# Range guard on the attention scores and feature magnitudes, with a runtime-selected general GAT path behind it

A Trainium2 kernel in raw Bass, reviewed for correctness before it was run.

## The reference

~~~python
import numpy as np
import jax
import jax.numpy as jnp
def _softmax(x, axis=-1):
    return jax.nn.softmax(x, axis=axis)
def _gelu(x):
    return jax.nn.gelu(x, approximate=True)
def _silu(x):
    return jax.nn.silu(x)
def _sigmoid(x):
    return jax.nn.sigmoid(x)
def _layernorm(x, axis=-1, eps=1e-05):
    m = jnp.mean(x, axis=axis, keepdims=True)
    v = jnp.var(x, axis=axis, keepdims=True)
    return (x - m) / jnp.sqrt(v + eps)
def _scatter_add(tgt, idx, src, axis=0):
    return tgt.at[idx].add(src)
def _segment_sum(src, seg, n):
    return jax.ops.segment_sum(src, seg, n)
kernel_name = 'mk_adj_resnorm_d1_adj_r2_7fc5fe'
def setup_inputs(seed: int=0):
    np.random.seed(seed)
    _w = jnp.asarray
    def _rec_inputs():
        import jax
        import jax.numpy as jnp
        _gk = jax.random.key(seed)
        x = -9.806e-05 + 1 * jax.random.normal(jax.random.fold_in(_gk, 1), (8192, 64), jnp.float32)
        _a = jax.random.bernoulli(jax.random.fold_in(_gk, 2), 0.000244141, (8192, 8192))
        _a = jnp.logical_or(_a, jnp.swapaxes(_a, -1, -2))
        _a = jnp.logical_or(_a, jnp.eye(8192, dtype=bool))
        adj = _a.astype(jnp.int32)
        return (x, adj)
    x, adj = _rec_inputs()
    def _L0_gnn_setup():
        import jax, jax.numpy as jnp
        import numpy as np
        N = 4096
        F_IN = 64
        F_OUT = 64
        NEG_SLOPE = 0.01
        MASK_FILL = -1000000000000.0
        key = jax.random.key(seed)
        k1, k2, k3, k4 = jax.random.split(key, 4)
        x = jax.random.normal(k1, (N, F_IN), dtype=jnp.float32)
        adj_matrix = jax.random.randint(k2, (N, N), 0, 2, dtype=jnp.int32)
        W = jax.random.normal(k3, (F_IN, F_OUT), dtype=jnp.float32) * (1.0 / np.sqrt(F_IN))
        a = jax.random.normal(k4, (2 * F_IN, 1), dtype=jnp.float32) * (1.0 / np.sqrt(2 * F_IN))
        return {'x': x, 'adj_matrix': adj_matrix, 'W': W, 'a': a}
    _L0_gnn_all = _L0_gnn_setup()
    _L0_gnn_in = {k: v for k, v in _L0_gnn_all.items() if k in ('W', 'a')}
    del _L0_gnn_all
    return {'x': x, 'adj': adj, 'L0_gnn_W': _L0_gnn_in['W'], 'L0_gnn_a': _L0_gnn_in['a']}
def reference(x, adj, L0_gnn_W, L0_gnn_a):
    import jax
    import jax.numpy as jnp
    def _L0_gnn_ref(x, adj_matrix, W, a):
        import jax, jax.numpy as jnp
        import numpy as np
        N = 4096
        F_IN = 64
        F_OUT = 64
        NEG_SLOPE = 0.01
        MASK_FILL = -1000000000000.0
        h = x @ W
        a1 = a[:F_OUT, 0]
        a2 = a[F_OUT:, 0]
        f1 = h @ a1
        f2 = h @ a2
        e = jax.nn.leaky_relu(f1[:, None] + f2[None, :], NEG_SLOPE)
        e = jnp.where(adj_matrix > 0, e, MASK_FILL)
        attention = jax.nn.softmax(e, axis=1)
        h_prime = attention @ h
        return jax.nn.elu(h_prime)
    x = _layernorm(x + _L0_gnn_ref(x, adj, L0_gnn_W, L0_gnn_a), axis=-1)
    return x
_drawn_inputs = setup_inputs
def setup_inputs(seed=0):
    import zlib
    import numpy as np
    out = dict(_drawn_inputs(seed))
    spreads = {}
    factors = {}
    for name, (base, spread) in spreads.items():
        noise = np.random.default_rng([zlib.crc32(name.encode()), seed]).standard_normal(out[name].shape)
        drawn = base * np.exp(spread * noise) if base else spread * noise
        out[name] = jnp.asarray(drawn.astype(out[name].dtype))
    for name, factor in factors.items():
        out[name] = (out[name] * factor).astype(out[name].dtype)
    return out
~~~

## The kernel before

This version passed the check below.

~~~python
from contextlib import ExitStack
import numpy as np
import concourse.bass as bass
from concourse import mybir
P = 128
ALU = mybir.AluOpType
ACT = mybir.ActivationFunctionType
AX_X = mybir.AxisListType.X
F32, F16, BF16, I32, U32 = mybir.dt.float32, mybir.dt.float16, mybir.dt.bfloat16, mybir.dt.int32, mybir.dt.uint32
RMAX = bass.bass_isa.ReduceOp.max
SLOPE = 0.01
EPS = 1e-5
ROWS = 1024
T = ROWS // P
COLS = 1024
B = COLS // P
HALF = T // 2
SCALE = 128.0
BY_DVE, BY_ACT, BY_POOL = (0, 4), (1, 5, 6), (2, 3, 7)
def gat_layer(nc, x, adj, W, a, out):
    N, F = x.shape
    S = N // ROWS
    NB = N // P
    CH = N // COLS
    PAIRS = CH // 2
    F1 = F + 1
    GC = 2 * F1
    PER_BANK = 512 // GC
    SPANS = [(k, min(k + PER_BANK, T)) for k in range(0, T, PER_BANK)]
    AB = len(SPANS)
    STEPS = 2 * B
    assert F == 64 and N % ROWS == 0 and CH % 2 == 0 and 2 * AB + 2 == 8
    x_tiles = x.rearrange("(s t p) f -> s p t f", p=P, t=T)
    out_tiles = out.rearrange("(s t p) f -> s p t f", p=P, t=T)
    adj_halves = adj.rearrange("(s h t p) (c w) -> s c h p t w", p=P, t=HALF, h=2, w=COLS)
    with ExitStack() as ctx:
        def sb(name, shape, dt):
            return ctx.enter_context(nc.sbuf_tensor(name, shape, dt))
        def sem(name):
            return ctx.enter_context(nc.semaphore(name))
        acc = ctx.enter_context(nc.psum_tensor("acc", [P, 2 * AB, 512], F32))
        turned = ctx.enter_context(nc.psum_tensor("turned", [P, 2, ROWS], BF16))
        ring = sb("ring", [P, 4, HALF, COLS], I32)
        marks = sb("marks", [P, 2, T, COLS], BF16)
        signs = sb("signs", [P, 2, ROWS], BF16)
        pos = sb("pos", [P, 4, ROWS], BF16)
        neg = sb("neg", [P, 4, ROWS], BF16)
        f1row = sb("f1row", [P, S, T // 2, 2, P], F32)
        parts = sb("parts", [P, NB, 2, GC], F16)
        h = sb("h", [P, NB, F1], F32)
        f12 = sb("f12", [P, NB, 2], F32)
        a_in = sb("a_in", [F, 2], F32)
        ident16 = sb("ident16", [P, P], BF16)
        zeros = sb("zeros", [P, P], BF16)
        ones = sb("ones", [P, P], F32)
        eps = sb("eps", [P, 1], F32)
        ab = sb("ab", [P, 2, NB, 1], F32)
        stat = sb("stat", [P, 1], F32)
        fmax = sb("fmax", [P, 3], F32)
        hcol = sb("hcol", [P, F1], F32)
        hsum = sb("hsum", [P, 1, F1], F32)
        sums = sb("sums", [P, 2, T, F1], F32)
        xin = sb("xin", [P, T, F], F32)
        dev = sb("dev", [P, T, F], F32)
        tiny = sb("tiny", [P, 6, T, 1], F32)
        def inside(place, start, *shape):
            size = int(np.prod(shape[1:]))
            flat = place[0:shape[0]].rearrange("p t f -> p (t f)")[:, start:start + size]
            names = "abc"[:len(shape) - 1]
            split = f"p ({' '.join(names)}) -> p {' '.join(names)}"
            return flat.rearrange(split, **dict(zip(names[1:], shape[2:]))), start + size
        wa1, end = inside(xin, 0, P, 2, P)
        wt2, end = inside(xin, end, F, 2, F)
        q, end = inside(xin, end, P, 2, NB)
        wblk, end = inside(dev, 0, P, 2, F + 2)
        w_in, end = inside(dev, end, P, F)
        ident, end = inside(dev, end, P, P)
        z, end = inside(dev, end, P, 2, NB)
        wide = sums[:].rearrange("p k t f -> p (k t) f")
        alone, recip, mean, var, root, rstd = (tiny[:, i] for i in range(6))
        x_all = f1row[:, S // 2:].rearrange("p s u e w -> p (s u e w)").rearrange("p (t f) -> p t f", f=F)
        xT = parts[:, NB // 2:].rearrange("p t k c -> p (t k c)")[:, 0:NB * F * 2].bitcast(F32) \
            .rearrange("p (u w) -> p u w", w=P)
        x_loaded, w_loaded, a_loaded = sem("x_loaded"), sem("w_loaded"), sem("a_loaded")
        adj_loaded = [sem(f"adj_loaded{i}") for i in range(4)]
        marked = {e: sem(f"marked_{e}") for e in ("dve", "act", "pool")}
        consts_ready, w_placed = sem("consts_ready"), sem("w_placed")
        product_made = sem("product_made")
        product_taken = {"dve": sem("product_taken_dve"), "act": sem("product_taken_act")}
        stat_ready, fmax_ready, shift_ready = sem("stat_ready"), sem("fmax_ready"), sem("shift_ready")
        q_ready, z_ready, ab_ready = sem("q_ready"), sem("z_ready"), sem("ab_ready")
        parts_ready, hcol_ready = sem("parts_ready"), sem("hcol_ready")
        turned_done, signs_made = sem("turned_done"), sem("signs_made")
        pos_made, neg_made, main_done = sem("pos_made"), sem("neg_made"), sem("main_done")
        acc_taken, agg_ready, recip_ready = sem("acc_taken"), sem("agg_ready"), sem("recip_ready")
        xin_loaded, below_ready, exp_ready = sem("xin_loaded"), sem("below_ready"), sem("exp_ready")
        y_ready, var_ready, root_ready = sem("y_ready"), sem("var_ready"), sem("root_ready")
        rstd_ready, out_ready, out_stored = sem("rstd_ready"), sem("out_ready"), sem("out_stored")
        dve_own, act_own, pool_own = sem("dve_own"), sem("act_own"), sem("pool_own")
        var_chain, root_chain, high_taken = sem("var_chain"), sem("root_chain"), sem("high_taken")
        passed = {nc.sync: sem("passed_sync"), nc.scalar: sem("passed_scalar"), nc.vector: sem("passed_vector"),
                  nc.gpsimd: sem("passed_gpsimd"), nc.tensor: sem("passed_tensor")}
        def hold(eng, signal, value):
            eng.wait_ge(signal, value).then_inc(passed[eng], 1)
        def at(kind, k):
            return acc[:, AB * kind + k // PER_BANK, GC * (k % PER_BANK):GC * (k % PER_BANK + 1)]
        products = [("wt", 0), ("wa", 0)] + [("xt", g) for g in range(NB // 8)] \
            + [("h", g) for g in range(NB // 4)] + [("f1", g) for g in range(2 * S)] + [("hsum", 0)]
        number = {p: n for n, p in enumerate(products)}
        BANKS = 2 * AB
        def taken(eng, n):
            eng.wait_ge(product_taken["act" if n % 2 else "dve"], n // 2 + 1)
        def take_products(eng, engine, copy):
            for n, (what, g) in enumerate(products):
                if ("act" if n % 2 else "dve") != engine:
                    continue
                bank = acc[:, n % BANKS]
                eng.wait_ge(product_made, n + 1)
                if what == "wt":
                    copy(wt2[:, 0], bank[0:F, 0:F])
                    last = copy(wt2[:, 1], bank[0:F, 0:F])
                elif what == "wa":
                    for r in range(2):
                        rows = slice(F * r, F * r + F)
                        copy(wblk[rows, r, F:F + 2], bank[rows, 0:2])
                        last = copy(wa1[rows, r, :], bank[rows, 0:1].to_broadcast([F, P]))
                elif what == "xt":
                    last = copy(xT[:, 4 * g:4 * g + 4], bank.rearrange("p (u w) -> p u w", w=P))
                elif what == "h":
                    rows = bank[:, 0:4 * (F + 2)].rearrange("p (t f) -> p t f", f=F + 2)
                    copy(h[:, 4 * g:4 * g + 4, 0:F], rows[:, :, 0:F])
                    last = copy(f12[:, 4 * g:4 * g + 4, :], rows[:, :, F:F + 2])
                elif what == "f1":
                    last = copy(f1row[:, g // 2, :, g % 2, :], bank.rearrange("p (u w) -> p u w", w=P))
                else:
                    last = copy(hsum[:, 0], bank[:, 0:F1])
                last.then_inc(product_taken[engine], 1)
                yield what, g
        def edges_marked(eng, chunks):
            hold(eng, marked["dve"], chunks * len(BY_DVE))
            hold(eng, marked["act"], chunks * len(BY_ACT))
            hold(eng, marked["pool"], chunks * len(BY_POOL))
        def may_mark(eng, s, c, k):
            hold(eng, adj_loaded[2 * (c % 2) + k // HALF], (s * CH + c - c % 2) * 8 + 16)
            if not (isinstance(s, int) and s == 0 and c < 2):
                hold(eng, turned_done, (s * CH + c - 1) * B)
        def tile_of(c, k):
            return ring[:, 2 * (c % 2) + k // HALF, k % HALF], marks[:, c % 2, k]
        def over_supers(eng, one):
            one(0, 0, False)
            one(1, 1, False)
            with eng.Fori(2, S - 1) as s:
                one(s, 2, False)
            one(S - 1, 2, True)
        num, below = sums[:, 0, :, 0:F], sums[:, 1, :, 0:F]
        block = ctx.enter_context(nc.Block())
        @block.sync
        def _(sp):
            def load(s, c):
                edges_marked(sp, s * CH + c - 1)
                for half in range(2):
                    src = adj_halves[bass.ds(s, 1), c, half].rearrange("s p t w -> p (s t) w")
                    sp.dma_start(ring[:, 2 * (c % 2) + half], src).then_inc(adj_loaded[2 * (c % 2) + half], 16)
            def rows_in(s):
                hold(sp, var_ready, s)
                sp.dma_start(xin[:], x_tiles[bass.ds(s, 1)].rearrange("s p t f -> p (s t) f")).then_inc(xin_loaded, 16)
            def rows_out(s):
                hold(sp, out_ready, s + 1)
                sp.dma_start(out_tiles[bass.ds(s, 1)].rearrange("s p t f -> p (s t) f"), dev[:]).then_inc(out_stored, 16)
            sp.dma_start(x_all, x.rearrange("(t p) f -> p t f", p=P)).then_inc(x_loaded, 16)
            sp.dma_start(w_in[0:F, :], W).then_inc(w_loaded, 16)
            sp.dma_start(w_in[F:2 * F, :], W).then_inc(w_loaded, 16)
            with nc.allow_non_contiguous_dma(reason="128 numbers"):
                sp.dma_start(a_in[:, :], a.rearrange("(c f) o -> f (c o)", c=2)).then_inc(a_loaded, 16)
            for c in range(2):
                for half in range(2):
                    sp.dma_start(ring[:, 2 * c + half], adj_halves[0, c, half]).then_inc(adj_loaded[2 * c + half], 16)
            def one(s, earlier, last):
                for c in range(CH):
                    if earlier or c > 1:
                        load(s, c)
                    if c == 2 and earlier:
                        rows_in(s - 1)
                    if c == 3 and earlier == 2:
                        rows_out(s - 2)
            over_supers(sp, one)
            rows_in(S - 1)
            rows_out(S - 2)
            rows_out(S - 1)
            sp.wait_ge(out_stored, 16 * S)
        @block.gpsimd
        def _(pool):
            nc.gpsimd.memset(ident, 0.0).then_inc(pool_own, 1)
            pool.wait_ge(pool_own, 1)
            nc.gpsimd.affine_select(out=ident, in_=ident, compare_op=ALU.not_equal, fill=1.0, base=0,
                                    pattern=[[-1, P]], channel_multiplier=1).then_inc(pool_own, 1)
            pool.wait_ge(pool_own, 2)
            nc.gpsimd.tensor_copy(ident16[:], ident)
            nc.gpsimd.memset(wblk, 0.0)
            nc.gpsimd.memset(wa1, 0.0)
            nc.gpsimd.memset(ones[:], 1.0)
            nc.gpsimd.memset(eps[:], EPS)
            nc.gpsimd.memset(zeros[:].bitcast(F32), 0.0)
            nc.gpsimd.memset(h[:, :, F:F1], 1.0).then_inc(consts_ready, 1)
            def mark(s, c):
                for k in BY_POOL:
                    may_mark(pool, s, c, k)
                    src, dst = tile_of(c, k)
                    nc.gpsimd.tensor_scalar(dst, src, 0, None, ALU.is_le).then_inc(marked["pool"], 1)
            mark(0, 0)
            pool.wait_ge(stat_ready, 1)
            nc.gpsimd.partition_all_reduce(fmax[:, 0:1], stat[:], P, RMAX).then_inc(fmax_ready, 1)
            OWN = 7
            def linked(s, n, ins):
                ins.then_inc(pool_own, 1)
                hold(pool, pool_own, s * OWN + (2 + n))
            def aggregate(s):
                hold(pool, acc_taken, s * BANKS + BANKS)
                pool.wait_ge(ab_ready, 1)
                for kind in range(2):
                    last = nc.gpsimd.tensor_tensor(sums[:, kind], sums[:, kind],
                                                   ab[:, kind, bass.ds(s * T, T)].to_broadcast([P, T, F1]), ALU.mult)
                linked(s, 1, last)
                linked(s, 2, nc.gpsimd.tensor_tensor(sums[:, 0], sums[:, 0], sums[:, 1], ALU.add))
                linked(s, 3, nc.gpsimd.tensor_scalar(alone, sums[:, 0, :, F:F1], 0.0, None, ALU.is_le))
                if isinstance(s, int) and s == 0:
                    taken(pool, number[("hsum", 0)])
                linked(s, 4, nc.gpsimd.tensor_tensor(sums[:, 1], hsum[:].to_broadcast([P, T, F1]),
                                                     alone.to_broadcast([P, T, F1]), ALU.mult))
                nc.gpsimd.tensor_tensor(sums[:, 0], sums[:, 0], sums[:, 1], ALU.add).then_inc(agg_ready, 1)
            def average(s):
                hold(pool, recip_ready, s + 1)
                linked(s, 5, nc.gpsimd.tensor_tensor(num, num, recip.to_broadcast([P, T, F]), ALU.mult))
                nc.gpsimd.tensor_scalar(below, num, 0.0, None, ALU.min).then_inc(below_ready, 1)
                linked(s, 6, nc.gpsimd.tensor_scalar(num, num, 0.0, -1.0, ALU.max, ALU.add))
                hold(pool, xin_loaded, s * 16 + 16)
                linked(s, 7, nc.gpsimd.tensor_tensor(xin[:], xin[:], num, ALU.add))
            def residual(s):
                hold(pool, exp_ready, s + 1)
                nc.gpsimd.tensor_tensor(xin[:], xin[:], below, ALU.add).then_inc(y_ready, 1)
            def normed(s):
                hold(pool, rstd_ready, s + 1)
                nc.gpsimd.tensor_tensor(dev[:], dev[:], rstd.to_broadcast([P, T, F]), ALU.mult).then_inc(out_ready, 1)
            def one(s, earlier, last):
                for c in range(CH):
                    if not (last and c == CH - 1):
                        mark(s + (c + 1) // CH, (c + 1) % CH)
                    if c == 1 and earlier == 2:
                        normed(s - 2)
                    if c == 1 and earlier:
                        aggregate(s - 1)
                    if c == 3 and earlier:
                        average(s - 1)
                    if c == 5 and earlier:
                        residual(s - 1)
            over_supers(pool, one)
            normed(S - 2)
            aggregate(S - 1)
            average(S - 1)
            residual(S - 1)
            normed(S - 1)
        @block.scalar
        def _(act):
            def copy(dst, src):
                return nc.scalar.copy(dst, src)
            act.wait_ge(consts_ready, 1)
            act.wait_ge(w_loaded, 32)
            for r in range(2):
                rows = slice(F * r, F * r + F)
                last = copy(wblk[rows, r, 0:F], w_in[rows, :])
            last.then_inc(w_placed, 1)
            for _ in take_products(act, "act", copy):
                pass
            def mark(s, c, k):
                may_mark(act, s, c, k)
                src, dst = tile_of(c, k)
                nc.scalar.activation(dst, src, ACT.Relu, bias=ones[:, 0:1], scale=-1.0).then_inc(marked["act"], 1)
            for k in BY_ACT:
                mark(0, 0, k)
            act.wait_ge(shift_ready, 1)
            nc.scalar.activation(q[:, 0], f12[:, :, 1], ACT.Exp, bias=fmax[:, 1:2])
            nc.scalar.activation(q[:, 1], f12[:, :, 1], ACT.Exp, bias=fmax[:, 2:3], scale=SLOPE).then_inc(q_ready, 1)
            act.wait_ge(z_ready, 1)
            nc.scalar.activation(ab[:, :, :, 0], z, ACT.Exp).then_inc(ab_ready, 1)
            def sign(s, jb):
                n = s * NB + jb
                if not (isinstance(s, int) and s == 0 and jb < 2):
                    hold(act, pos_made, n - 1)
                row = f1row[:, bass.ds(s, 1)].rearrange("p s u e w -> p (s u e w)")
                nc.scalar.activation(signs[:, jb % 2], row, ACT.Sign, bias=f12[:, jb, 1:2]).then_inc(signs_made, 1)
            def exp_below(s):
                act.wait_ge(below_ready, s + 1)
                nc.scalar.activation(below, below, ACT.Exp).then_inc(exp_ready, 1)
            def inverse_root(s):
                act.wait_ge(var_ready, s + 1)
                nc.scalar.activation(root, var, ACT.Ln, bias=eps[:], scale=1.0 / F).then_inc(act_own, 1)
                act.wait_ge(act_own, s + 1)
                nc.scalar.activation(root, root, ACT.Exp, scale=-0.5).then_inc(root_ready, 1)
            def one(s, earlier, last):
                for c in range(CH):
                    for q_ in range(B):
                        sign(s, c * B + q_)
                        ahead = c + 1
                        if q_ in ACT_AT and not (last and ahead == CH):
                            mark(s + ahead // CH, ahead % CH, BY_ACT[ACT_AT.index(q_)])
                    if c == 4 and earlier:
                        exp_below(s - 1)
                    if c == 7 and earlier:
                        inverse_root(s - 1)
            ACT_AT = [1, 3, 5, 7][:len(BY_ACT)]
            over_supers(act, one)
            exp_below(S - 1)
            inverse_root(S - 1)
        @block.vector
        def _(dve):
            own = [0]
            def link(ins):
                own[0] += 1
                ins.then_inc(dve_own, 1)
                dve.wait_ge(dve_own, own[0])
            def copy(dst, src):
                return nc.vector.tensor_copy(dst, src)
            def mark(s, c, k):
                may_mark(dve, s, c, k)
                src, dst = tile_of(c, k)
                nc.vector.tensor_scalar(dst, src, 0, None, ALU.is_le).then_inc(marked["dve"], 1)
            take = take_products(dve, "dve", copy)
            for what, g in take:
                if what == "h" and g >= NB // 4 - 2:
                    break
            for g in (NB // 4 - 2, NB // 4 - 1):
                taken(dve, number[("h", g)])
            nc.vector.reduce_max(stat[:], f12[:, :, 1], AX_X).then_inc(stat_ready, 1)
            for what, g in take:
                if what == "f1" and g >= 2 * S - 2:
                    break
            dve.wait_ge(fmax_ready, 1)
            nc.vector.tensor_scalar(fmax[:, 1:2], fmax[:, 0:1], -1.0, None, ALU.mult)
            nc.vector.tensor_scalar(fmax[:, 2:3], fmax[:, 0:1], -SLOPE, None, ALU.mult).then_inc(shift_ready, 1)
            link(nc.vector.tensor_scalar(z[:, 0], f12[:, :, 0], fmax[:, 0:1], 1.0 - SLOPE, ALU.add, ALU.mult))
            link(nc.vector.tensor_scalar(z[:, 1], z[:, 0], -1.0, 0.0, ALU.mult, ALU.min))
            nc.vector.tensor_scalar(z[:, 0], z[:, 0], 0.0, None, ALU.min).then_inc(z_ready, 1)
            for k in BY_DVE:
                mark(0, 0, k)
            dve.wait_ge(q_ready, 1)
            for g in range(4):
                blocks = slice(16 * g, 16 * g + 16)
                if g == 2:
                    dve.wait_ge(product_made, number[("hsum", 0)])
                for kind in range(2):
                    w = q[:, kind, blocks].rearrange("p (t o) -> p t o", o=1).to_broadcast([P, 16, F1])
                    high, low = parts[:, blocks, kind, 0:F1], parts[:, blocks, kind, F1:GC]
                    link(nc.vector.scalar_tensor_tensor(wide, h[:, blocks], SCALE, w, ALU.mult, ALU.mult))
                    link(nc.vector.tensor_copy(high, wide))
                    last = nc.vector.tensor_tensor(low, wide, high, ALU.subtract)
                    if kind == 0:
                        link(last)
                last.then_inc(parts_ready, 1)
                dve.wait_ge(parts_ready, g + 1)
            nc.vector.tensor_reduce(hcol[:], h[:].rearrange("p t f -> p f t"), AX_X, ALU.add).then_inc(hcol_ready, 1)
            for _ in take:
                pass
            def step(s, jb):
                n = s * NB + jb
                dve.wait_ge(turned_done, n + 1)
                dve.wait_ge(signs_made, n + 1)
                if not (isinstance(s, int) and s == 0 and jb < 4):
                    dve.wait_ge(main_done, n - 3)
                nc.vector.tensor_tensor(pos[:, jb % 4], signs[:, jb % 2], turned[:, jb % 2], ALU.is_gt) \
                    .then_inc(pos_made, 1)
                dve.wait_ge(pos_made, n + 1)
                nc.vector.tensor_tensor(neg[:, jb % 4], pos[:, jb % 4], turned[:, jb % 2], ALU.is_equal) \
                    .then_inc(neg_made, 1)
            def take_sums(s):
                dve.wait_ge(main_done, s * NB + NB)
                banks = [(kind, b, k0, k1) for kind in range(2) for b, (k0, k1) in enumerate(SPANS)]
                for i in range(BANKS + 1):
                    if i < BANKS:
                        kind, b, k0, k1 = banks[i]
                        high = acc[:, i, 0:GC * (k1 - k0)].rearrange("p (k c) -> p k c", c=GC)[:, :, 0:F1]
                        copy(sums[:, kind, k0:k1], high).then_inc(high_taken, 1)
                    if i:
                        kind, b, k0, k1 = banks[i - 1]
                        low = acc[:, i - 1, 0:GC * (k1 - k0)].rearrange("p (k c) -> p k c", c=GC)[:, :, F1:GC]
                        dve.wait_ge(high_taken, s * BANKS + i)
                        nc.vector.tensor_tensor(sums[:, kind, k0:k1], sums[:, kind, k0:k1], low, ALU.add) \
                            .then_inc(acc_taken, 1)
            def reciprocal(s):
                dve.wait_ge(agg_ready, s + 1)
                nc.vector.reciprocal(recip, sums[:, 0, :, F:F1]).then_inc(recip_ready, 1)
            def linked(chain, value, ins):
                ins.then_inc(chain, 1)
                dve.wait_ge(chain, value)
            def variance(s):
                dve.wait_ge(y_ready, s + 1)
                linked(var_chain, s * 4 + 1, nc.vector.tensor_reduce(mean, xin[:], AX_X, ALU.add))
                linked(var_chain, s * 4 + 2, nc.vector.tensor_scalar(mean, mean, -1.0 / F, None, ALU.mult))
                if not (isinstance(s, int) and s == 0):
                    dve.wait_ge(out_stored, s * 16)
                linked(var_chain, s * 4 + 3, nc.vector.tensor_tensor(dev[:], xin[:], mean.to_broadcast([P, T, F]), ALU.add))
                linked(var_chain, s * 4 + 4, nc.vector.tensor_tensor(below, dev[:], dev[:], ALU.mult))
                nc.vector.tensor_reduce(var, below, AX_X, ALU.add).then_inc(var_ready, 1)
            def refine(s):
                dve.wait_ge(root_ready, s + 1)
                if not (isinstance(s, int) and s == 0):
                    dve.wait_ge(out_ready, s)
                linked(root_chain, s * 4 + 1, nc.vector.tensor_scalar(mean, var, 1.0 / F, EPS, ALU.mult, ALU.add))
                linked(root_chain, s * 4 + 2, nc.vector.tensor_tensor(rstd, root, root, ALU.mult))
                linked(root_chain, s * 4 + 3, nc.vector.tensor_tensor(rstd, rstd, mean, ALU.mult))
                linked(root_chain, s * 4 + 4, nc.vector.tensor_scalar(rstd, rstd, -0.5, 1.5, ALU.mult, ALU.add))
                nc.vector.tensor_tensor(rstd, rstd, root, ALU.mult).then_inc(rstd_ready, 1)
            DVE_AT = [2, 5]
            def one(s, earlier, last):
                for c in range(CH):
                    for q_ in range(B):
                        step(s, c * B + q_)
                        ahead = c + 1
                        if q_ in DVE_AT and not (last and ahead == CH):
                            mark(s + ahead // CH, ahead % CH, BY_DVE[DVE_AT.index(q_)])
                    if c == 0 and earlier == 2:
                        refine(s - 2)
                    if c == 2 and earlier:
                        reciprocal(s - 1)
                    if c == 6 and earlier:
                        variance(s - 1)
                take_sums(s)
            over_supers(dve, one)
            refine(S - 2)
            reciprocal(S - 1)
            variance(S - 1)
            refine(S - 1)
        @block.tensor
        def _(pe):
            pe.wait_ge(consts_ready, 1)
            pe.wait_ge(w_loaded, 32)
            for n, (what, g) in enumerate(products):
                bank = acc[:, n % BANKS]
                if n >= BANKS:
                    taken(pe, n - BANKS)
                if what == "wt":
                    last = nc.tensor.transpose(bank[0:F, 0:F], w_in[0:F, :], ident[0:F, 0:F])
                elif what == "wa":
                    taken(pe, number[("wt", 0)])
                    pe.wait_ge(a_loaded, 16)
                    last = nc.tensor.matmul(bank[:, 0:2], wt2.rearrange("f r k -> f (r k)"), a_in[:, :],
                                            start=True, stop=True)
                elif what == "xt":
                    pe.wait_ge(x_loaded, 16)
                    for i in range(4):
                        u = 4 * g + i
                        last = nc.tensor.transpose(bank[:, P * i:P * i + P],
                                                   x_all[:, 2 * u:2 * u + 2].rearrange("p t f -> p (t f)"), ident)
                elif what == "h":
                    taken(pe, number[("xt", g // 2)])
                    taken(pe, number[("wa", 0)])
                    pe.wait_ge(w_placed, 1)
                    for i in range(2):
                        last = nc.tensor.matmul(bank[:, 2 * (F + 2) * i:2 * (F + 2) * (i + 1)], xT[:, 2 * g + i],
                                                wblk.rearrange("p r f -> p (r f)"), start=True, stop=True)
                elif what == "f1":
                    taken(pe, number[("xt", g // 2)])
                    last = nc.tensor.matmul(bank, wa1[:, g % 2],
                                            xT[:, 4 * (g // 2):4 * (g // 2) + 4].rearrange("p u w -> p (u w)"),
                                            start=True, stop=True)
                else:
                    pe.wait_ge(hcol_ready, 1)
                    last = nc.tensor.matmul(bank[:, 0:F1], ones[:], hcol[:], start=True, stop=True)
                last.then_inc(product_made, 1)
            for n in range(len(products) - BANKS, len(products)):
                taken(pe, n)
            def turn(slot, b, place):
                for k in range(T):
                    last = nc.tensor.transpose(turned[:, place, P * k:P * k + P], marks[:, slot, k, P * b:P * b + P],
                                               ident16[:])
                last.then_inc(turned_done, 1)
            def zero(b):
                nc.tensor.matmul(acc[:, b].rearrange("p (o c) -> p o c", c=P), zeros[:],
                                 zeros[:].rearrange("p (o c) -> p o c", o=1).to_broadcast([P, 4, P]), start=True, stop=True)
            for b in range(BANKS):
                zero(b)
            edges_marked(pe, 1)
            turn(0, 0, 0)
            turn(0, 1, 1)
            def pair(s, m, last):
                pe.wait_ge(parts_ready, m + 1)
                for i in range(STEPS):
                    n = s * NB + (m * STEPS + i)
                    pe.wait_ge(neg_made, n + 1)
                    ahead = i + 2
                    if not (last and ahead >= STEPS):
                        if ahead % B == 0:
                            edges_marked(pe, s * CH + (m * 2 + (ahead // B + 1)))
                        turn(ahead // B % 2, ahead % B, i % 2)
                    for kind, edges in enumerate((pos, neg)):
                        weights = parts[:, bass.ds(m * STEPS + i, 1), kind].rearrange("p t c -> p (t c)")
                        for k in range(T):
                            ins = nc.tensor.matmul(at(kind, k), edges[:, i % 4, P * k:P * k + P], weights,
                                                   start=False, stop=True, skip_group_check=True)
                    ins.then_inc(main_done, 1)
            with pe.Fori(0, S - 1) as s:
                with pe.Fori(0, PAIRS) as m:
                    pair(s, m, False)
                for b in range(BANKS):
                    pe.wait_ge(acc_taken, s * BANKS + (b + 1))
                    zero(b)
            with pe.Fori(0, PAIRS - 1) as m:
                pair(S - 1, m, False)
            pair(S - 1, PAIRS - 1, True)
_INS = ["x", "adj", "L0_gnn_W", "L0_gnn_a"]
def kernel(**inputs):
    import numpy as _np
    import concourse.bacc as _bacc
    from concourse import mybir as _mybir
    from concourse.bass_utils import run_bass_kernel_spmd as _run
    nc = _bacc.Bacc("TRN2", target_bir_lowering=False, num_devices=1)
    arrays, args = {}, []
    for name in _INS:
        arr = _np.ascontiguousarray(inputs[name])
        arrays[f"in_{name}_dram"] = arr
        args.append(nc.dram_tensor(f"in_{name}_dram", arr.shape, _mybir.dt.from_np(arr.dtype), kind="ExternalInput").ap())
    out = nc.dram_tensor("out_0_dram", inputs["x"].shape, _mybir.dt.float32, kind="ExternalOutput").ap()
    gat_layer(nc, *args, out)
    return _run(nc, [arrays], core_ids=[0]).results[0]["out_0_dram"]
~~~

## The change

The fast path separates the softmax weights into per-row and per-column exponentials and splits the products of `h` and the per-column exponentials into two fp16 parts, which is accurate only while the spread of `f2` and the size of `h` stay moderate. The change measures max(f2), max(-f2) and the per-partition sum of squares of `h`, reduces them over the partitions, and turns three comparisons with `LIMITS` into an integer `flag`. Every engine loads the flag after the fast path and, if it is set, recomputes the output one 128-row tile at a time with an ordinary masked softmax. That general path reuses the fast path's buffers (`ring`, `marks`, `pos`, `neg`, `signs`, `sums`, `xin`, `dev`, `acc`), so it needs almost no new SBUF.

~~~diff
--- before.py
+++ after.py
@@ -32,8 +32,9 @@
     assert F == 64 and N % ROWS == 0 and CH % 2 == 0 and 2 * AB + 2 == 8
     x_tiles = x.rearrange("(s t p) f -> s p t f", p=P, t=T)
     out_tiles = out.rearrange("(s t p) f -> s p t f", p=P, t=T)
     adj_halves = adj.rearrange("(s h t p) (c w) -> s c h p t w", p=P, t=HALF, h=2, w=COLS)
+    LIMITS = (6.0, 448.0 ** 2, NB * F / 64.0)
     with ExitStack() as ctx:
         def sb(name, shape, dt):
             return ctx.enter_context(nc.sbuf_tensor(name, shape, dt))
         def sem(name):
@@ -55,8 +56,12 @@
         ones = sb("ones", [P, P], F32)
         eps = sb("eps", [P, 1], F32)
         ab = sb("ab", [P, 2, NB, 1], F32)
         stat = sb("stat", [P, 1], F32)
+        bound = sb("bound", [P, 3], F32)
+        bounds = sb("bounds", [P, 3], F32)
+        beyond = sb("beyond", [P, 2], F32)
+        flag = sb("flag", [P, 1], I32)
         fmax = sb("fmax", [P, 3], F32)
         hcol = sb("hcol", [P, F1], F32)
         hsum = sb("hsum", [P, 1, F1], F32)
         sums = sb("sums", [P, 2, T, F1], F32)
@@ -95,8 +100,16 @@
         acc_taken, agg_ready, recip_ready = sem("acc_taken"), sem("agg_ready"), sem("recip_ready")
         xin_loaded, below_ready, exp_ready = sem("xin_loaded"), sem("below_ready"), sem("exp_ready")
         y_ready, var_ready, root_ready = sem("y_ready"), sem("var_ready"), sem("root_ready")
         rstd_ready, out_ready, out_stored = sem("rstd_ready"), sem("out_ready"), sem("out_stored")
+        bound_ready, bounds_ready, flag_ready = sem("bound_ready"), sem("bounds_ready"), sem("flag_ready")
+        g_loaded, g_stored, g_ident_ready, g_row_made, g_row_taken = (
+            sem(n) for n in ("g_loaded", "g_stored", "g_ident_ready", "g_row_made", "g_row_taken"))
+        g_scored, g_masked, g_weighted, g_turns, g_copied, g_added = (
+            sem(n) for n in ("g_scored", "g_masked", "g_weighted", "g_turns", "g_copied", "g_added"))
+        g_below_ready, g_exp_ready, g_var_ready, g_root_ready, g_out_ready, g_dve_own, g_act_own = (
+            sem(n) for n in ("g_below_ready", "g_exp_ready", "g_var_ready", "g_root_ready", "g_out_ready",
+                             "g_dve_own", "g_act_own"))
         dve_own, act_own, pool_own = sem("dve_own"), sem("act_own"), sem("pool_own")
         var_chain, root_chain, high_taken = sem("var_chain"), sem("root_chain"), sem("high_taken")
         passed = {nc.sync: sem("passed_sync"), nc.scalar: sem("passed_scalar"), nc.vector: sem("passed_vector"),
                   nc.gpsimd: sem("passed_gpsimd"), nc.tensor: sem("passed_tensor")}
@@ -151,9 +164,21 @@
             one(1, 1, False)
             with eng.Fori(2, S - 1) as s:
                 one(s, 2, False)
             one(S - 1, 2, True)
+        halves = ring[:].rearrange("p (a b) t w -> p a (b t w)", a=2)
+        g_adj, g_scores = halves[:, 0], halves[:, 1].bitcast(F32)
+        g_f2row = marks[:].rearrange("p a t w -> p (a t w)").bitcast(F32)
+        g_mask = pos[:].rearrange("p a w -> p (a w)").bitcast(F32)
+        g_turned = neg[:].rearrange("p a w -> p (a w)").bitcast(F32).rearrange("p (g w) -> p g w", g=4)
+        g_ident = signs[:, 0, 0:2 * P].bitcast(F32)
+        g_h, g_below, g_sq, g_dev, g_x = sums[:, 0, 0, 0:F], sums[:, 0, 1, 0:F], sums[:, 0, 2, 0:F], dev[:, 0], xin[:, 0]
+        g_max, g_sum, g_recip, g_mean, g_var, g_root, g_rstd = (sums[:, 1, i, 0:1] for i in range(7))
         num, below = sums[:, 0, :, 0:F], sums[:, 1, :, 0:F]
+        def where_needed(eng, general):
+            eng.wait_ge(flag_ready, 1)
+            with eng.If(eng.value_load(flag[0:1, 0:1], min_val=0, max_val=1) > 0):
+                general()
         block = ctx.enter_context(nc.Block())
         @block.sync
         def _(sp):
             def load(s, c):
@@ -187,8 +212,17 @@
             rows_in(S - 1)
             rows_out(S - 2)
             rows_out(S - 1)
             sp.wait_ge(out_stored, 16 * S)
+            def general():
+                with sp.Fori(0, NB) as t:
+                    hold(sp, g_stored, t * 16)
+                    sp.dma_start(g_adj, adj[bass.ds(t * P, P), :]).then_inc(g_loaded, 16)
+                    sp.dma_start(g_x, x[bass.ds(t * P, P), :]).then_inc(g_loaded, 16)
+                    hold(sp, g_out_ready, t + 1)
+                    sp.dma_start(out[bass.ds(t * P, P), :], g_dev).then_inc(g_stored, 16)
+                sp.wait_ge(g_stored, 16 * NB)
+            where_needed(sp, general)
         @block.gpsimd
         def _(pool):
             nc.gpsimd.memset(ident, 0.0).then_inc(pool_own, 1)
             pool.wait_ge(pool_own, 1)
@@ -252,14 +286,23 @@
                     if c == 3 and earlier:
                         average(s - 1)
                     if c == 5 and earlier:
                         residual(s - 1)
+            pool.wait_ge(bound_ready, 2)
+            nc.gpsimd.partition_all_reduce(bounds[:], bound[:], P, RMAX).then_inc(bounds_ready, 1)
             over_supers(pool, one)
             normed(S - 2)
             aggregate(S - 1)
             average(S - 1)
             residual(S - 1)
             normed(S - 1)
+            def general():
+                pool.wait_ge(g_loaded, 16)
+                nc.gpsimd.memset(g_ident, 0.0).then_inc(g_ident_ready, 1)
+                pool.wait_ge(g_ident_ready, 1)
+                nc.gpsimd.affine_select(out=g_ident, in_=g_ident, compare_op=ALU.not_equal, fill=1.0, base=0,
+                                        pattern=[[-1, P]], channel_multiplier=1).then_inc(g_ident_ready, 1)
+            where_needed(pool, general)
         @block.scalar
         def _(act):
             def copy(dst, src):
                 return nc.scalar.copy(dst, src)
@@ -281,8 +324,10 @@
             nc.scalar.activation(q[:, 0], f12[:, :, 1], ACT.Exp, bias=fmax[:, 1:2])
             nc.scalar.activation(q[:, 1], f12[:, :, 1], ACT.Exp, bias=fmax[:, 2:3], scale=SLOPE).then_inc(q_ready, 1)
             act.wait_ge(z_ready, 1)
             nc.scalar.activation(ab[:, :, :, 0], z, ACT.Exp).then_inc(ab_ready, 1)
+            squares = pos[:].rearrange("p a w -> p (a w)").rearrange("p (t f) -> p t f", f=F)
+            nc.scalar.activation(squares, h[:, :, 0:F], ACT.Square, accum_out=bound[:, 2:3]).then_inc(bound_ready, 1)
             def sign(s, jb):
                 n = s * NB + jb
                 if not (isinstance(s, int) and s == 0 and jb < 2):
                     hold(act, pos_made, n - 1)
@@ -310,8 +355,23 @@
             ACT_AT = [1, 3, 5, 7][:len(BY_ACT)]
             over_supers(act, one)
             exp_below(S - 1)
             inverse_root(S - 1)
+            def general():
+                act.wait_ge(g_row_taken, NB // 4)
+                with act.Fori(0, NB) as t:
+                    hold(act, g_stored, t * 16)
+                    nc.scalar.activation(g_scores, g_f2row, ACT.Lrelu, bias=f12[:, bass.ds(t, 1), 0:1]
+                                         .rearrange("p t o -> p (t o)")).then_inc(g_scored, 1)
+                    hold(act, g_masked, t + 1)
+                    nc.scalar.activation(g_scores, g_scores, ACT.Exp, bias=g_max, accum_out=g_sum).then_inc(g_weighted, 1)
+                    hold(act, g_below_ready, t + 1)
+                    nc.scalar.activation(g_below, g_below, ACT.Exp).then_inc(g_exp_ready, 1)
+                    hold(act, g_var_ready, t + 1)
+                    nc.scalar.activation(g_root, g_var, ACT.Ln, bias=eps[:], scale=1.0 / F).then_inc(g_act_own, 1)
+                    hold(act, g_act_own, t + 1)
+                    nc.scalar.activation(g_root, g_root, ACT.Exp, scale=-0.5).then_inc(g_root_ready, 1)
+            where_needed(act, general)
         @block.vector
         def _(dve):
             own = [0]
             def link(ins):
@@ -330,8 +390,11 @@
                     break
             for g in (NB // 4 - 2, NB // 4 - 1):
                 taken(dve, number[("h", g)])
             nc.vector.reduce_max(stat[:], f12[:, :, 1], AX_X).then_inc(stat_ready, 1)
+            nc.vector.tensor_reduce(bound[:, 1:2], f12[:, :, 1], AX_X, ALU.min)
+            link(nc.vector.tensor_copy(bound[:, 0:1], stat[:]))
+            nc.vector.tensor_scalar(bound[:, 1:2], bound[:, 1:2], -1.0, None, ALU.mult).then_inc(bound_ready, 1)
             for what, g in take:
                 if what == "f1" and g >= 2 * S - 2:
                     break
             dve.wait_ge(fmax_ready, 1)
@@ -424,12 +487,64 @@
                     if c == 6 and earlier:
                         variance(s - 1)
                 take_sums(s)
             over_supers(dve, one)
+            dve.wait_ge(bounds_ready, 1)
+            link(nc.vector.tensor_tensor(beyond[:, 0:1], bounds[:, 0:1], bounds[:, 1:2], ALU.add))
+            link(nc.vector.tensor_scalar(beyond[:, 0:1], beyond[:, 0:1], LIMITS[0], None, ALU.is_le))
+            link(nc.vector.tensor_scalar(beyond[:, 1:2], bounds[:, 2:3], LIMITS[1], None, ALU.is_le))
+            link(nc.vector.tensor_tensor(beyond[:, 0:1], beyond[:, 0:1], beyond[:, 1:2], ALU.mult))
+            link(nc.vector.tensor_scalar(beyond[:, 1:2], bounds[:, 2:3], LIMITS[2], None, ALU.is_ge))
+            link(nc.vector.tensor_tensor(beyond[:, 0:1], beyond[:, 0:1], beyond[:, 1:2], ALU.mult))
+            nc.vector.tensor_scalar(flag[:], beyond[:, 0:1], 0.0, None, ALU.is_equal).then_inc(flag_ready, 1)
             refine(S - 2)
             reciprocal(S - 1)
             variance(S - 1)
             refine(S - 1)
+            def general():
+                def own(t, n, ins):
+                    ins.then_inc(g_dve_own, 1)
+                    dve.wait_ge(g_dve_own, t * OWN + n)
+                for g in range(NB // 4):
+                    dve.wait_ge(g_row_made, g + 1)
+                    copy(g_f2row[:, 4 * P * g:4 * P * (g + 1)], acc[:, g % 4]).then_inc(g_row_taken, 1)
+                QUARTER = N // 4
+                OWN = 23
+                with dve.Fori(0, NB) as t:
+                    dve.wait_ge(g_loaded, t * 32 + 32)
+                    dve.wait_ge(g_scored, t + 1)
+                    for i in range(4):
+                        span = slice(QUARTER * i, QUARTER * (i + 1))
+                        nc.vector.scalar_tensor_tensor(g_scores[:, span], g_adj[:, span], 0.0, g_scores[:, span],
+                                                       ALU.is_gt, ALU.mult)
+                        own(t, 2 * i + 1, nc.vector.tensor_scalar(g_mask, g_adj[:, span], 0.0, -1e12, ALU.is_le, ALU.mult))
+                        own(t, 2 * i + 2, nc.vector.tensor_tensor(g_scores[:, span], g_scores[:, span], g_mask, ALU.add))
+                    own(t, 9, nc.vector.reduce_max(g_max, g_scores, AX_X))
+                    nc.vector.tensor_scalar(g_max, g_max, -1.0, None, ALU.mult).then_inc(g_masked, 1)
+                    for g in range(NB // 4):
+                        dve.wait_ge(g_turns, t * (NB // 4) + (g + 1))
+                        copy(g_turned[:, g % 4], acc[:, g % 4]).then_inc(g_copied, 1)
+                    dve.wait_ge(g_added, t + 1)
+                    own(t, 10, nc.vector.reciprocal(g_recip, g_sum))
+                    own(t, 11, nc.vector.tensor_scalar(g_h, acc[:, 5, 0:F], g_recip, None, ALU.mult))
+                    nc.vector.tensor_scalar(g_below, g_h, 0.0, None, ALU.min).then_inc(g_below_ready, 1)
+                    own(t, 12, nc.vector.tensor_scalar(g_h, g_h, 0.0, -1.0, ALU.max, ALU.add))
+                    own(t, 13, nc.vector.tensor_tensor(g_h, g_h, g_x, ALU.add))
+                    dve.wait_ge(g_exp_ready, t + 1)
+                    own(t, 14, nc.vector.tensor_tensor(g_h, g_h, g_below, ALU.add))
+                    own(t, 15, nc.vector.reduce_sum(g_mean, g_h, AX_X))
+                    own(t, 16, nc.vector.tensor_scalar(g_mean, g_mean, -1.0 / F, None, ALU.mult))
+                    own(t, 17, nc.vector.tensor_scalar(g_dev, g_h, g_mean, None, ALU.add))
+                    own(t, 18, nc.vector.tensor_tensor(g_sq, g_dev, g_dev, ALU.mult))
+                    nc.vector.reduce_sum(g_var, g_sq, AX_X).then_inc(g_var_ready, 1)
+                    dve.wait_ge(g_root_ready, t + 1)
+                    own(t, 19, nc.vector.tensor_scalar(g_mean, g_var, 1.0 / F, EPS, ALU.mult, ALU.add))
+                    own(t, 20, nc.vector.tensor_tensor(g_rstd, g_root, g_root, ALU.mult))
+                    own(t, 21, nc.vector.tensor_tensor(g_rstd, g_rstd, g_mean, ALU.mult))
+                    own(t, 22, nc.vector.tensor_scalar(g_rstd, g_rstd, -0.5, 1.5, ALU.mult, ALU.add))
+                    own(t, 23, nc.vector.tensor_tensor(g_rstd, g_rstd, g_root, ALU.mult))
+                    nc.vector.tensor_scalar(g_dev, g_dev, g_rstd, None, ALU.mult).then_inc(g_out_ready, 1)
+            where_needed(dve, general)
         @block.tensor
         def _(pe):
             pe.wait_ge(consts_ready, 1)
             pe.wait_ge(w_loaded, 32)
@@ -505,8 +620,36 @@
                     zero(b)
             with pe.Fori(0, PAIRS - 1) as m:
                 pair(S - 1, m, False)
             pair(S - 1, PAIRS - 1, True)
+            def general():
+                pe.wait_ge(g_ident_ready, 2)
+                for g in range(NB // 4):
+                    if g >= 4:
+                        pe.wait_ge(g_row_taken, g - 3)
+                    for i in range(4):
+                        last = nc.tensor.matmul(acc[:, g % 4, P * i:P * i + P],
+                                                f12[:, 4 * g + i, 1:2].to_broadcast([P, P]), g_ident, start=True, stop=True)
+                    last.then_inc(g_row_made, 1)
+                pe.wait_ge(g_row_taken, NB // 4)
+                def turn_weights(g):
+                    for i in range(4):
+                        last = nc.tensor.transpose(acc[:, g % 4, P * i:P * i + P],
+                                                   g_scores[:, P * (4 * g + i):P * (4 * g + i + 1)], g_ident)
+                    last.then_inc(g_turns, 1)
+                with pe.Fori(0, NB) as t:
+                    pe.wait_ge(g_weighted, t + 1)
+                    turn_weights(0)
+                    for g in range(NB // 4):
+                        if g + 1 < NB // 4:
+                            turn_weights(g + 1)
+                        pe.wait_ge(g_copied, t * (NB // 4) + (g + 1))
+                        for i in range(4):
+                            last = nc.tensor.matmul(acc[:, 5, 0:F], g_turned[:, g % 4, P * i:P * i + P],
+                                                    h[:, 4 * g + i, 0:F], start=(g == 0 and i == 0),
+                                                    stop=(g == NB // 4 - 1 and i == 3))
+                    last.then_inc(g_added, 1)
+            where_needed(pe, general)
 _INS = ["x", "adj", "L0_gnn_W", "L0_gnn_a"]
 def kernel(**inputs):
     import numpy as _np
     import concourse.bacc as _bacc
~~~

## The check

The check is the build for the chip, then a run in the instruction-level simulator with its race detector on. The run must end, and the outputs must be finite and agree with the reference within bounds. The ways it can end:

A. it passes
B. a data race: two accesses to the same memory (SBUF, PSUM or DRAM) that nothing orders, a PSUM bank conflict among them
C. a semaphore race: a wait that different increments can meet, or an increment or clear that is not ordered with a wait and can change what the wait sees
D. deadlock or hang: instructions wait on each other for ever, whether the build finds the cycle, the simulator stops, or the run times out
E. NaN or inf turns up in an output or on the way
F. wrong values: finite, but they differ from the reference by more than the check allows
G. a read of memory that was never written or still holds another tile's data, or an access out of bounds
H. the build refuses the kernel: no space, an operand or instruction that the hardware rules do not allow, or a check of the builder such as low-precision accumulation
I. the chip stops the program with an error

## The review, before the run

**DVE preamble, `stat` and `bound` (least trusted).** The new sequence follows `reduce_max(stat[:], ...).then_inc(stat_ready, 1)`. It is `tensor_reduce(bound[:, 1:2], ..., ALU.min)`, then `link(nc.vector.tensor_copy(bound[:, 0:1], stat[:]))`, then the negation of `bound[:, 1:2]`.
- The `link` on the copy covers the negation's read of the minimum.
- Nothing covers the copy's own read of `stat`. `reduce_max` increments `stat_ready`, but only Pool waits on it. DVE reaches the copy with no wait, and one unrelated reduction in between.
- The Trainium skill's VectorE page says a same-engine read after write is not made safe by the pipeline drain. It also reports that one intervening op hid the effect on silicon, so values may come out right.
- A detector that works from semaphores would still see an unordered write and read.
- The old code waits on every such read. DVE waits on its own `product_taken` before `reduce_max`, and on its own `pos_made` in `step`. `take_sums` waits on `high_taken` although two other DVE ops lie between the copy and the add. That last wait would be pointless if intervening ops counted as order.

**`bound_ready`.** There is one increment from DVE and one from ACT, and Pool waits for 2, so both are required. ACT's comes after `shift_ready`, which follows DVE's, so the increments are also ordered. All three columns of `bound` are written before Pool reads them.

**Square into `pos`.** The output is 64·64 = 4096 bf16 elements, exactly `pos`. DVE first writes `pos` after `signs_made >= 1`, which comes from a later ACT instruction. ACT's read of `h`, including its own copies, is covered through DVE's `taken` waits and `shift_ready`. Safe.

**Deadlock.** Pool now waits for `bound_ready` before `over_supers`. ACT reaches Square after products, first marks, `shift_ready` and `z_ready`. These need only Pool's constants, `mark(0, 0)` and `fmax_ready`, all earlier on Pool. ACT's products are the odd ones and exclude `hsum` (number 42). There is no cycle.

**Flag arithmetic.** Every read of `beyond` follows a linked write, and `own[0]` counts only straight-line code. `flag_ready` has one increment, and every engine, DVE included, waits on it before `value_load`.

**Is the general path taken?** The standard deviation of `f2` is near sqrt(64/128) ≈ 0.71. Over 8192 nodes the spread is about 7.7·0.71 ≈ 5.4, under 6.0 but not by much. The per-partition sum of squares is near 4096, inside [64, 200704]. The likely flag is 0.

**General path, if taken.**
- The views fit: `g_f2row` has 8192 fp32, `g_mask` 2048, `g_turned` 4×512 and each half of `ring` 8192.
- DVE makes 23 `own` increments per trip, matching `OWN = 23`. `g_loaded` rises 32 per trip and `g_copied` 16.
- Pool's `g_loaded >= 16` can be met by either of two DMAs, which is a weak wait. It matters only with the flag set.

**Space.** With 32-byte rounding the listed tensors take about 212,800 bytes per partition against about 208 KiB (per the Trainium skill's SBUF page). The four new small tensors add 128. It fits, narrowly; coarser rounding or hidden allocations could break it. There are about 72 semaphores out of the 256 on the core, of which some are reserved.

**Operands.** The accumulator output is fp32, PSUM outputs in `acc` are fp32, and each matmul output fits one bank. DVE's paired SBUF inputs all start at partition 0. `value_load`, `If` and `Lrelu` must be accepted by the builder, which the code alone does not prove.

**Numerics.** Fast-path arithmetic is unchanged.

Chances: A 0.28, B 0.54, C 0.03, D 0.02, E 0.01, F 0.02, G 0.01, H 0.08, I 0.01.
Forecast: B.

## The result

The version failed with a data race.

~~~text
RaceCondition: Single-core race (core 0)
READ(stat) without proper synchronization with prior op WRITE(stat) which is DVE instruction #23, but this READ is only synchronized with DVE instructions through #22.
Prior Instruction I-2062 : DVE TensorReduce wait:S[product_taken_act]>=13 out=[dt.float32@stat_set:[[1, 128], [1, 1]]] in=[dt.float32@f12_set+1:[[128, 128], [2, 64]]] op=AluOpType.max axis=AxisListType.X  update:S[stat_ready]++1
Current Instruction I-2064 : DVE TensorCopy out=[dt.float32@bound_set:[[3, 128], [1, 1]]] in=[dt.float32@stat_set:[[1, 128], [1, 1]]]  update:S[dve_own]++1
~~~

## The repair

A later version passed the same check. Against the failing version:

~~~diff
--- before.py
+++ after.py
@@ -392,6 +392,7 @@
                 taken(dve, number[("h", g)])
             nc.vector.reduce_max(stat[:], f12[:, :, 1], AX_X).then_inc(stat_ready, 1)
             nc.vector.tensor_reduce(bound[:, 1:2], f12[:, :, 1], AX_X, ALU.min)
+            dve.wait_ge(stat_ready, 1)
             link(nc.vector.tensor_copy(bound[:, 0:1], stat[:]))
             nc.vector.tensor_scalar(bound[:, 1:2], bound[:, 1:2], -1.0, None, ALU.mult).then_inc(bound_ready, 1)
             for what, g in take:
~~~

## Why

The fault is in three lines of the DVE stream and the lack of a wait between them:

- `nc.vector.reduce_max(stat[:], f12[:, :, 1], AX_X).then_inc(stat_ready, 1)` writes `stat`.
- `nc.vector.tensor_reduce(bound[:, 1:2], f12[:, :, 1], AX_X, ALU.min)` follows and does not touch `stat`.
- `link(nc.vector.tensor_copy(bound[:, 0:1], stat[:]))` reads `stat`.
- No DVE wait stands between the first and the third.

The copy's `link` makes the engine wait on `dve_own` after the copy, so it protects what comes next. It does nothing for the copy's own input. `stat_ready` is raised by the maximum, but in the failing version the only wait on it is Pool's `pool.wait_ge(stat_ready, 1)`.

The numbers in the message can be counted out. Products are numbered `wt` 0, `wa` 1, `xt` 2 to 9 and `h` 10 to 25. DVE takes the even ones. Before the `break` at `h` group 14 (product 24) it issues:

- 2 copies for `wt`;
- 4 copies for products 2, 4, 6 and 8;
- 16 copies for the eight even `h` products, two each.

That is 22 instructions. The last of them brings `product_taken_dve` to 13. The loop `for g in (NB // 4 - 2, NB // 4 - 1):` then waits for products 24 and 25, that is for 13 on each of the two `product_taken` semaphores. The second of these waits is the `S[product_taken_act]>=13` printed on I-2062.

So DVE has waited for its own instructions up to the 22nd, and the maximum is the 23rd. This agrees with the report: the write "is DVE instruction #23", and the read is "only synchronized with DVE instructions through #22". The copy, I-2064, comes two places later with no wait printed on it. I-2063, between them, is by code order the minimum reduction. Program order on DVE, even with an instruction in between, does not count as order for the detector here.

The repair adds `dve.wait_ge(stat_ready, 1)` directly before the copy. `stat_ready` has exactly one increment, from the maximum itself, so the value 1 can only mean that this instruction has completed. A wait does not lower the value, so Pool's wait on the same semaphore is unaffected. No cycle arises, because the increment comes earlier in DVE's own order.

This is a cure: the read is now held until the write has completed. The wait stands after the minimum reduction, which therefore still has no semaphore wait on the maximum. The printed difference has no other line, and the repaired version passed.

Reducing `f12` straight into `bound[:, 0:1]`, still under the `link`, would remove the read of `stat`; it was not run.

The evidence leaves some things open. The flag's value in the passing run is not shown. If it was 0, the bodies passed to `where_needed` were built but not executed, and their waits, such as `pool.wait_ge(g_loaded, 16)` against two DMAs that both raise `g_loaded`, were not tested. The accuracy of the limits is not tested by this fault either.

## On a chip

Probably no harm in this exact sequence, but nothing guarantees it: the Trainium skill's "VectorE: DVE Perf Modes" page reports stale reads between consecutive unsynchronised DVE ops, and reports that one intervening DVE op, which the minimum reduction supplies here, removed them. If the copy did read a stale `stat`, the code shows that `bound` and so `flag` could be wrong, selecting or skipping the general path wrongly, while `fmax` would stay right because Pool waits on `stat_ready`. No chip run is shown.

## The review in hindsight

The review named the right pair of instructions and forecast the right letter. The deciding step was to separate what a `link` covers: "The `link` on the copy covers the negation's read of the minimum" and "Nothing covers the copy's own read of `stat`."

It then asked whether the intervening reduction could stand in for a wait, and answered from the passing code, where `take_sums` waits on `high_taken` across other DVE ops. That precedent turned a skill-page remark about silicon into a forecast about the detector.

One detail is overstated. "Two other DVE ops lie between the copy and the add" holds for the second to the fifth of the six adds. For the first and the last, at `i == 1` and `i == BANKS`, only one op lies between. Those two are the closest parallel, since here too exactly one op intervenes; the review's argument does not depend on the difference.

## What to carry to other kernels

When a change adds a new reader of an existing value on the engine that wrote it, look for a wait on that engine between the write and the new read; a semaphore that only another engine waits on does not by itself order that read. A helper that increments and waits after an instruction orders what follows it; it does not order that instruction's own reads after earlier writes. An unrelated instruction in between may hide a stale read on the chip, but the race detector above did not accept it as order.
